# A change to a kernel

A Trainium2 kernel in raw Bass. Each change is traced through the code before it is run; then its result is given, and at the end why.

## The inputs

From the reference program:

~~~python
kernel_name = 'mk_recurrent_d2_jaxref_r8_d5fcc0'
~~~

The reference program's inputs, by name, type and shape:

~~~text
L0_attn_x: float32 [8, 256, 128]
L0_attn_W_in: float32 [256, 128]
L0_attn_W_conv: float32 [128, 1, 4]
L0_attn_b_conv: float32 [128]
L0_attn_W_xproj: float32 [32, 128]
L0_attn_W_dt: float32 [128, 128]
L0_attn_b_dt: float32 [128]
L0_attn_A_log: float32 [128, 16]
L0_attn_ln_gamma: float32 [128]
L0_attn_ln_beta: float32 [128]
L0_attn_W_out: float32 [128, 128]
L0_attn_b_out: float32 [128]
L0_ffn_Wr: float32 [128, 8]
L0_ffn_br: float32 [8]
L0_ffn_ln_g: float32 [128]
L0_ffn_ln_b: float32 [128]
L0_ffn_W1: float32 [8, 128, 512]
L0_ffn_b1: float32 [8, 512]
L0_ffn_W2: float32 [8, 512, 128]
L0_ffn_b2: float32 [8, 128]
L1_attn_in_proj_w: float32 [512, 128]
L1_attn_conv_w: float32 [256, 1, 4]
L1_attn_conv_b: float32 [256]
L1_attn_x_proj_w: float32 [192, 64]
L1_attn_dt_proj_w: float32 [256, 16]
L1_attn_dt_proj_b: float32 [256]
L1_attn_A_log: float32 [256, 16]
L1_attn_Dskip: float32 [256]
L1_attn_out_proj_w: float32 [128, 256]
L1_ffn_w_router: float32 [128, 8]
L1_ffn_w_gating: float32 [128, 8]
L1_ffn_w_gate: float32 [8, 128, 512]
L1_ffn_w_up: float32 [8, 128, 512]
L1_ffn_w_down: float32 [8, 512, 128]
~~~

## The kernel

This version passes the check below. Parts that the changes do not touch are left out, as marked.

~~~python
import concourse.bass as bass
from concourse import mybir
from contextlib import ExitStack
F32 = mybir.dt.float32
F32R = mybir.dt.float32r
ALU = mybir.AluOpType
ACT = mybir.ActivationFunctionType
AXX = mybir.AxisListType.X
B, L, D = 8, 256, 128
NB = 2
T = NB * L
PAIRS = B // NB
TT = T // 128
E, FT = 8, 4
UNITS = E * FT
N = 16
KC = 4
J1 = 2
C1 = J1 * N
Y_BANK, OUT_BANK, HID_BANK, DRIVE_BANK, UP_BANK, DX_BANK, HEAD_BANK = 0, 1, 2, 4, 5, 6, 7
# ... lines 21 to 24 left out
CWR = 2
LATE = 6
LAG1 = 3
# ... lines 28 to 35 left out
BLOCK = 256
BLOCKS = (B * L - E) // BLOCK + E
PACK = dict(w1=FT * 128, w2=FT * D, b1=FT, b2=D)
PACK_COLS = sum(PACK.values())
ROUTE = dict(before=128, iota=NT * E, steps=E * E, blocks=BLOCKS * E, lane=1)
PE0 = {1: "xin", 9: "z", 13: "dt", 15: "row"}
# ... lines 42 to 62 stand in the diff
CH0 = [UNITS * i + (2 * c if i < PAIRS - 1 else int(1.5 * c)) for i in range(PAIRS) for c in range(N)]
CHUNKS1 = [c if c < 8 else c - 1 for c in range(C1)]
SCAN1 = [at + 1 for at in CHUNKS1]
DECAYS1 = [[c for c in range(2, C1) if FT * e + 3 <= SCAN1[c] <= FT * e + 6] for e in range(E)]
PLACE = [k % SIX for k in range(UNITS - FT)] + [0, 1, 4, 5]
SUM_LAG1 = 4
# ... lines 69 to 75 stand in the diff
LAST_SUM_AT = [max(CHUNKS1[group[-1]] + (4 if len(group) > 1 else 3), LATE + 1) for group in LAST_GROUPS]
LAST_Y = [LAST_OF[N * m + N - 1] + 1 for m in range(J1)]
FINISH_Y0 = CHUNKS1[N - 1] + SUM_LAG1 + 1
DVE_TAIL = {36: "y", 39: "yn1 yn2", 42: "shift"}
# ... lines 80 to 104 stand in the diff
PRODUCT_OF = []
for group in GROUPS0:
    free = range(RING_Y if len(group) == 1 else RING_Y - 1)
    PRODUCT_OF.append(min(free, key=lambda k: max([n for n, at in enumerate(PRODUCT_OF) if at == k], default=-1)))
def added(n):
    return sum(1 for group in GROUPS0[:n + 1] if len(group) > 1)
# ... lines 111 to 122 left out
def now(slots, u):
    if isinstance(slots, dict):
        return slots.get(u, "").split()
    return [c for c, at in enumerate(slots) if at == u]
def steps(slots):
    return " ".join(slots.values()).split()
def tile_of(step):
    digits = [c for c in step if c.isdigit()]
    return int(digits[0]) if digits else 0
def pair_tail(own, last, s):
    i, u = divmod(s, UNITS)
# ... lines 134 to 140 stand in the diff
STREAM = [item for e in range(E) for item in ([EXTRA[e]] if e in EXTRA else []) + list(range(FT * e, FT * e + FT))]
assert len(STREAM) % HIDS == 0
def stream_bank(item):
# ... lines 144 to 148 left out
    return earlier[-1] if earlier else None
def added_last(c):
    return sum(1 for group in LAST_GROUPS for k in group[1:] if k < c)
# ... lines 152 to 158 stand in the diff
def freed(k, pair):
    earlier = [n for n in range(k) if PLACE[n] == PLACE[k]]
# ... lines 161 to 164 left out
    return max(n for n in range(UNITS) if PLACE[n] == PLACE[k]) + 1 - UNITS
class Signal:
    def __init__(self, sem, per0, per1, start):
        self.sem, self.per0, self.per1, self.start = sem, per0, per1, start
    def at0(self, i, n):
        return i * self.per0 + n + self.start
    def at1(self, i, n):
        return i * self.per1 + n + self.start + PAIRS * self.per0
class Chain:
    def __init__(self, eng, sem):
        self.eng, self.sem, self.n = eng, sem, 0
# ... lines 176 to 179 left out
def build(nc, x, out, x1, crow, cwrow, sorted_in, sorted_out, w):
    ctx = ExitStack()
    with ctx:
        sb = lambda name, shape, dt=F32: ctx.enter_context(nc.sbuf_tensor(name, shape, dt))
        def tiles(ap):
            return ap.rearrange("p (k d) -> p k d", k=TT)
# ... lines 186 to 205 left out
        xw = sb("xw", [128, 2, T])
        stage = xw
        negA0, negA1 = sb("negA0", [128, N]), sb("negA1", [128, J1 * N])
        half, ones = sb("half", [128, TT]), sb("ones", [128, 1])
        ones128, top_row = sb("ones128", [128, 128]), sb("top_row", [128, 128])
        warm = sb("warm", [128, 1])
        idle = sb("idle", [128, 1])
        xt, xn = sb("xt", [128, TT, D]), sb("xn", [128, TT, D])
        XNP = sb("XNP", [128, NB, KC - 1 + L])
        XNT = XNP[:, :, KC - 1:]
# ... lines 216 to 221 left out
        shift = sb("shift", [128, TT])
        veps_t, rstd_t = sb("veps_t", [128, TT]), sb("rstd_t", [128, TT])
# ... lines 224 to 231 left out
        lg, lexp = sb("lg", [128, 2 * TT, E]), sb("lexp", [128, 2 * TT, E])
        lmax, lsum, linv = sb("lmax", [128, 2 * TT]), sb("lsum", [128, 2 * TT]), sb("linv", [128, 2 * TT])
        cw = sb("cw", [128, TT, E])
        cwT = sb("cwT", [E, T])
# ... lines 236 to 240 left out
        XH, XL, XR = sb("XH", [128, T], F32R), sb("XL", [128, T], F32R), sb("XR", [128, T])
# ... lines 242 to 255 left out
        cwb = sb("cwb", [128, CWR, T])
# ... lines 257 to 273 left out
        yT, ynT = xd, xd[:, 1, :]
        xr, so = sb("xr", [128, TT, D]), sb("so", [128, TT, D])
        yn = so
# ... lines 277 to 311 left out
        head_read = sig("head_read", len(BANK0), len(BANK1))
# ... lines 313 to 326 left out
        xw_ready, silu_ready, up_ps = sig("xw_ready", 0, E), sig("silu_ready", 0, UNITS, 2), sig("up_ps", 0, UNITS, FT + 1)
        yfT_ready, yf_ps, tg_ready, g_ready = sig("yfT_ready", 0, 1), sig("yf_ps", 0, 1), sig("tg_ready"), sig("g_ready", 1, 1, 2)
        yT_ready, y_ps, yn_ready, ynT_ps, ynT_ready = sig("yT_ready", 1, J1), sig("y_ps", 1, 0), sig("yn_ready", 1, 0), sig("ynT_ps", 1, 0), sig("ynT_ready", 1, 0)
        tshift_ready = sig("tshift_ready", 1, 0, 0)
        tvar_ready, trstd_ready = sig("tvar_ready", 1, 0), sig("trstd_ready", 1, 0)
        yz_ready = sig("yz_ready", 0, J1)
        s_ps, s_read, gated, out_ready = sig("s_ps"), sig("s_read", 1, 0), sig("gated"), sig("out_ready")
# ... lines 334 to 336 left out
        def so_tile(i):
            return tiles(wu[:, i, :]) if i < 2 else so[:, :, :]
        def tail_bank(i):
            return bank[Y_BANK if i == PAIRS - 1 else UP_BANK]
# ... lines 341 to 347 left out
        def by_batch(ap):
            return ap.rearrange("p (b l) -> p b l", b=NB)
        def use0(signal, j, step):
            return signal.sem, signal.at0(j, BANK0.index(step) + 1)
        def use1(signal, j, step):
            return signal.sem, signal.at1(j, bank_order(j).index(step) + 1)
        def in0(i):
            return lambda signal, n: signal.at0(i, n)
# ... lines 356 to 361 left out
        def first_pair(j):
            return isinstance(j, int) and j == 0
        def over_e(ap):
            return ap.rearrange("p (k a) -> p k a", a=1).to_broadcast((128, ap.shape[1], E))
        def col0(name, k=0):
            return vec0[:, V0[name] + k:V0[name] + k + 1]
# ... lines 368 to 370 left out
        def _(sp):
# ... lines 372 to 405 left out
            def send_rows(j, layer, m):
                sp.wait_ge(*(use0(head_read, j, "row") if layer == 0 else use1(head_read, j, f"row{m}")))
# ... lines 408 to 422 left out
            def load_cw(j, e):
                if j == 0 and e == 0:
                    sp.wait_ge(state_used.sem, state_used.at0(0, max(g for g in range(PAIRS * N) if CB_OF[g] == ROWS) + 1))
                if j > 0 or e >= CWR:
                    sp.wait_ge(xw_ready.sem, xw_ready.at1(j, e - CWR + 1))
# ... lines 428 to 430 left out
                sp.dma_start(cwb[:, e % CWR, :], src).then_inc(cw_in[e % CWR].sem, 16)
            def send_cw(j):
                sp.wait_ge(*use1(head_read, j, "cwT"))
                sp.dma_start(cwrow[j % 2, :, :], cwT[:, :]).then_inc(cw_out.sem, 16)
            def send_out(i, layer):
                at = out_ready.at0 if layer == 0 else out_ready.at1
                sp.wait_ge(out_ready.sem, at(i, 1))
                sp.dma_start(tokens(x1 if layer == 0 else out, i), so_tile(i) if layer == 0 else so[:, :, :]).then_inc(x_out.sem, 16)
            def load_residual(i, layer):
                at = out_ready.at0 if layer == 0 else out_ready.at1
                sp.wait_ge(out_ready.sem, at(i, 0))
                sp.dma_start(xr[:, :, :], tokens(x if layer == 0 else x1, i)).then_inc(r_in.sem, 16)
# ... lines 443 to 460 left out
            for s in range(PAIRS * UNITS):
# ... lines 462 to 471 left out
                for step in now(ACT10 if i == PAIRS - 1 else ACT0, u):
# ... lines 473 to 476 left out
                    if step in ("row0", "row1"):
                        send_rows(0, 1, int(step[3]))
                if s == UP_AT[-1] + 2:
                    load_residual(0, 0)
                for j in now(GATED_AT, s - 3):
                    send_out(j, 0)
                    load_residual(j + 1, 0)
# ... lines 484 to 490 stand in the diff
                    load_wu(0)
                    load_wu(1)
                if s == DOWN_AT[-1] + 6:
                    sp.wait_ge(blk_down.sem, blk_down.at0(0, BLOCKS))
                for e in range(E):
                    if s == (DOWN_AT[-1] + 6 + e if e < 6 else 3 * UNITS + 2 + e):
# ... lines 497 to 499 left out
            for i in range(PAIRS):
# ... lines 501 to 507 left out
                    load_x(1)
                    load_cw(0, 1)
# ... lines 510 to 516 stand in the diff
                        load_residual(i, 1)
                    for step in ([] if last else now(ACT1, u)):
                        if step == "cwT":
                            send_cw(i + 1)
                        if step in ("row0", "row1"):
# ... lines 522 to 532 left out
        def _(dve):
# ... lines 534 to 542 left out
            def variance(means, var, var_sig):
# ... lines 544 to 547 left out
                v.tensor_scalar(var, means[:, :, 1], EPS, None, ALU.add).then_inc(var_sig.sem, 1)
# ... lines 549 to 596 left out
            def route_slots():
# ... lines 598 to 618 left out
                v.tensor_scalar(rows_of[:, :], owner_f[:, :], r_lane, None, ALU.add).then_inc(rows_of_ready.sem, 1)
# ... lines 620 to 631 left out
            def head0(name, j):
# ... lines 633 to 636 left out
                if name == "xs":
                    dve.wait_ge(th_ready.sem, th_ready.at0(j, 1))
                    dve.wait_ge(dx_ready.sem, dx_ready.at0(j, 0))
                    v.scalar_tensor_tensor(out=xs[:, 0, :], in0=th[:, :], scalar=1.0, in1=conv[:, 0, :],
                                           op0=ALU.add, op1=ALU.mult).then_inc(xs_ready.sem, 1)
                if name == "zx":
                    dve.wait_ge(*use0(head_ps, j, "z"))
                    dve.wait_ge(xs_ready.sem, xs_ready.at0(j, 1))
                    v.tensor_tensor(xs[:, 1, :], xs[:, 0, :], bank[HEAD_BANK][:, :], ALU.mult).then_inc(head_read.sem, 1)
# ... lines 646 to 649 left out
            def form_delta(at, k, m, tiles_, decayed):
# ... lines 651 to 653 left out
                v.tensor_tensor(delta[:, k, :], sp_x[:, m, :], sp_l[:, m, :], ALU.add).then_inc(delta_ready.sem, 1)
# ... lines 655 to 663 left out
            def scan0(g):
# ... lines 665 to 668 left out
                v.tensor_tensor_scan(state[:, g % RING, :], place0(g), drive, 0.0, ALU.mult, ALU.add).then_inc(state_ready.sem, 1)
# ... lines 670 to 680 left out
            def scan(at, c):
# ... lines 682 to 684 left out
                v.tensor_tensor_scan(state[:, c % RING, :], decay[:, PLACE[c], :], drive, 0.0,
                                     ALU.mult, ALU.add).then_inc(state_ready.sem, 1)
            def tail(i, name):
                if name == "y":
                    dve.wait_ge(summed.sem, summed.at0(0, SUMMED_BY[i]))
                    v.tensor_tensor(yT[:, 0, :], x_tile(i), bank[Y_BANK][:, :], ALU.add).then_inc(yT_ready.sem, 1)
                if name == "yn1":
                    dve.wait_ge(y_ps.sem, y_ps.at0(i, 1))
# ... lines 693 to 698 stand in the diff
                        dve.wait_ge(yn_ready.sem, yn_ready.at0(i, 0))
                    v.scalar_tensor_tensor(out=shift_t[:, :], in0=mv_t[:, :, 0], scalar=-1.0, in1=rstd_t[:, :],
                                           op0=ALU.mult, op1=ALU.mult).then_inc(tshift_ready.sem, 1)
            def gate0(i):
                dve.wait_ge(tg_ready.sem, tg_ready.at0(i, 1))
                v.scalar_tensor_tensor(out=tg[:, :, :], in0=tg[:, :, :], scalar=1.0, in1=got, op0=ALU.add, op1=ALU.mult).then_inc(g_ready.sem, 1)
            def gated0(i):
                dve.wait_ge(g_ready.sem, g_ready.at0(i, 1))
                dve.wait_ge(s_read.sem, s_read.at0(i, 1))
                for k in range(TT):
                    here = so_tile(i)[:, k, :]
                    last = v.scalar_tensor_tensor(out=here, in0=tg[:, k, :], scalar=hp[:, TT * i + k:TT * i + k + 1], in1=here,
                                                  op0=ALU.mult, op1=ALU.mult)
                last.then_inc(gated.sem, 1)
            def slot0(s):
# ... lines 714 to 723 left out
                for k, name in pair_tail(DVE_TAIL, DVE_TAIL_LAST, s):
                    tail(k, name)
                for e in now(SPLIT_LOW_AT, s):
                    split_low(e)
                for k in now(GATE_AT, s):
                    gate0(k)
                for k in now(GATED_AT, s):
                    gated0(k)
# ... lines 732 to 739 stand in the diff
                    dve.wait_ge(x_in.sem, x_in.at1(j, 16))
                    row_sums(xt)
                if name == "var1":
                    variance(mv, veps[:, :], var_ready)
                if name == "xn":
                    dve.wait_ge(xn_ready.sem, xn_ready.at1(j, 0))
                    dve.wait_ge(rstd_ready.sem, rstd_ready.at1(j, 1))
                    v.scalar_tensor_tensor(out=shift[:, :], in0=mv[:, :, 0], scalar=-1.0, in1=rstd[:, :],
                                           op0=ALU.mult, op1=ALU.mult).then_inc(shift_ready.sem, 1)
                if name == "lmax":
                    dve.wait_ge(*use1(head_ps, j, "logits"))
                    lps = bank[HEAD_BANK][:, 0:2 * TT * E].rearrange("p (k e) -> p k e", e=E)
                    step(v.tensor_reduce(lmax[:, :], lps, AXX, ALU.max))
                    v.tensor_tensor(lg[:, :, :], lps, over_e(lmax[:, :]), ALU.subtract).then_inc(head_read.sem, 1)
                if name == "soft1":
                    dve.wait_ge(lexp_ready.sem, lexp_ready.at1(j, 1))
                    step(v.tensor_reduce(lsum[:, :], lexp[:, :, :], AXX, ALU.add))
                    step(v.reciprocal(linv[:, :], lsum[:, :]))
                    step(v.tensor_tensor(lexp[:, :, :], lexp[:, :, :], over_e(linv[:, :]), ALU.mult))
                if name == "soft2":
                    step(v.tensor_tensor(cw[:, :, :], lexp[:, 0:TT, :], lexp[:, TT:, :], ALU.mult))
                    step(v.tensor_reduce(lsum[:, 0:TT], cw[:, :, :], AXX, ALU.add))
                    step(v.tensor_scalar(lsum[:, 0:TT], lsum[:, 0:TT], 1e-9, None, ALU.add))
                if name == "soft3":
                    step(v.reciprocal(linv[:, 0:TT], lsum[:, 0:TT]))
                    v.tensor_tensor(cw[:, :, :], cw[:, :, :], over_e(linv[:, 0:TT]), ALU.mult).then_inc(choice_ready.sem, 1)
                if name in ("rest0", "rest1"):
                    rounding(m, sp_u_ready.at1(j, m + 1))
                if name == "low":
                    low1(j)
                if name == "del0":
                    form_delta(lambda signal, n: signal.at1(j, n), 0, 0, J1, decay_ready.at0(PAIRS - 1, 0) if first_pair(j) else decay_ready.at1(j, -N))
            def low1(i):
                dve.wait_ge(xh_ready.sem, xh_ready.at1(i, 1))
                v.tensor_tensor(by_batch(XL[:, :]), XNT, by_batch(XH[:, :].bitcast(F32)), ALU.subtract).then_inc(xl_ready.sem, 1)
# ... lines 775 to 779 left out
            def finish_y(i, m):
                dve.wait_ge(kept_ready.sem, kept_ready.at1(i, 1))
                if i == PAIRS - 1:
                    dve.wait_ge(summed.sem, summed.at0(0, len(GROUPS0) + LAST_Y[m]))
                    v.tensor_tensor(yT[:, m, :], xd[:, m, :], bank[HEAD_BANK][:, :], ALU.add).then_inc(yT_ready.sem, 1)
                else:
                    dve.wait_ge(group_ready.sem, group_ready.at1(i, m + 1))
                    v.tensor_tensor(yT[:, m, :], xd[:, m, :], product[:, m, :], ALU.add).then_inc(yT_ready.sem, 1)
                if m == 1:
                    dve.wait_ge(yT_ready.sem, yT_ready.at1(i, 2))
                    dve.wait_ge(yz_ready.sem, yz_ready.at1(i, 1))
# ... lines 791 to 797 stand in the diff
                        form_drive(at, c, c // N, J1)
                    scan(at, c)
# ... lines 800 to 805 left out
                if u > 0:
                    for c in now(CHUNKS1, u)[:1]:
# ... lines 808 to 813 stand in the diff
                    for name in now(DVE1, u):
                        head1(name, i + 1)
            def late1(i, u):
                if u < 2:
                    finish_hidden(i, UNITS - 2 + u)
                if u == 3:
                    finish_y(i, 1)
                if u == 5:
                    dve.wait_ge(tg_ready.sem, tg_ready.at1(i, 1))
                    v.scalar_tensor_tensor(out=g[:, :, :], in0=tg[:, :, :], scalar=1.0, in1=tiles(bank[mixture_bank(i)][:, :]),
                                           op0=ALU.add, op1=ALU.mult).then_inc(g_ready.sem, 1)
                if u == 5:
                    dve.wait_ge(g_ready.sem, g_ready.at1(i, 1))
                    dve.wait_ge(s_ps.sem, s_ps.at1(i, 1))
                    dve.wait_ge(x_out.sem, x_out.at1(i, 0))
                    v.tensor_tensor(so[:, :, :], g[:, :, :], tiles(bank[Y_BANK][:, :]), ALU.mult).then_inc(gated.sem, 1)
            first_late = lambda u: late0(PAIRS - 1, u)
            v.memset(half[:, :], -0.5).then_inc(setup_dve.sem, 1)
            v.memset(yfT[:, :], 0.0).then_inc(zero_ready.sem, 1)
            v.memset(ones[:, :], 1.0).then_inc(setup_dve.sem, 1)
# ... lines 834 to 840 left out
            for k in range(SIX):
                v.memset(by_batch(decay[:, k, :])[:, :, 0:1], 0.0).then_inc(setup_dve.sem, 1)
# ... lines 843 to 869 left out
            route_choice()
            head0("delta", 0)
# ... lines 872 to 881 stand in the diff
            for u in range(LATE, UNITS):
                slot1(PAIRS - 1, u)
            for u in range(LATE):
                late1(PAIRS - 1, u)
        @block.gpsimd
        def _(pool):
# ... lines 888 to 893 left out
            def root(var, out_, var_at, sig_var, done):
                pool.wait_ge(sig_var.sem, var_at)
                p.tensor_tensor(out_, var, half[:, :], ALU.pow).then_inc(done.sem, 1)
# ... lines 897 to 914 left out
            def fetch(i):
                if i == 0:
                    for k in range(2):
                        pool.wait_ge(blk_out_done[k].sem, blk_out_done[k].at0(0, 16 * len(range(k, BLOCKS, 2))))
# ... lines 919 to 929 left out
            def head1(name, j):
                if name == "var1":
                    root(veps[:, :], rstd[:, :], var_ready.at1(j, 1), var_ready, rstd_ready)
                if name in ("less0", "less1"):
                    m = int(name[4])
                    log_less(m, sp_c_ready.at1(j, m + 1))
            def multiply1(i, c):
# ... lines 937 to 944 left out
                if k == 0:
                    if i == 0:
                        pool.wait_ge(summed.sem, summed.at0(0, len(GROUPS0)))
# ... lines 948 to 959 left out
            def multiply_last(c):
# ... lines 961 to 965 left out
                group, here = LAST_GROUPS[n], product[:, n % PRODS, :]
                if c == group[0]:
                    if n < PRODS:
                        pool.wait_ge(yT_ready.sem, yT_ready.at1(i - 1, n + 1))
                    else:
                        pool.wait_ge(summed.sem, summed.at0(0, len(GROUPS0) + n - PRODS + 1))
                    p.tensor_tensor(here, state[:, c % RING, :], cs, ALU.mult).then_inc(state_used.sem, 1)
                else:
# ... lines 974 to 979 left out
                    p.tensor_tensor(here, here, addend, ALU.add).then_inc(last_ready.sem, 1)
# ... lines 981 to 1004 left out
            def fold_conv():
# ... lines 1006 to 1011 left out
                p.tensor_tensor(w_x, w_x, xw[:, 0, 0:J1 * 128], ALU.mult).then_inc(cv_ready.sem, 1)
            def slot0(s):
# ... lines 1014 to 1025 left out
                for k in now(GATHER_AT, s):
                    fetch(k)
                for k in now(GATED_AT, s - 1):
                    add_residual(so_tile(k), in0(k))
            def add_residual(tile, at):
                pool.wait_ge(gated.sem, at(gated, 1))
# ... lines 1032 to 1045 stand in the diff
                    weigh_tokens(i, 0)
                if u == 0:
                    weigh_tokens(i, 1)
                for c in now(CHUNKS1, u - 1):
                    multiply1(i, c)
                if u > 0 and late:
                    late(u)
                at = in1(i)
                if u == LATE + 2:
# ... lines 1055 to 1058 left out
                    p.tensor_tensor(delta[:, 1, :], sp_x[:, 1, :], sp_l[:, 1, :], ALU.add).then_inc(delta_ready.sem, 1)
# ... lines 1060 to 1073 left out
            first_late = lambda u: late0(PAIRS - 1, u)
# ... lines 1075 to 1080 left out
            second_root(2)
            second_root(3)
            fold_conv()
# ... lines 1084 to 1093 stand in the diff
            for u in range(LATE, UNITS):
                slot1(PAIRS - 1, u)
            for u in range(LATE):
                late1(PAIRS - 1, u)
        @block.scalar
        def _(act):
# ... lines 1100 to 1123 left out
            def softplus(src, m, bdt, at_x, at_delta, at_l):
# ... lines 1125 to 1127 left out
                a.activation(sp_x[:, m, :], src[:, :], ACT.Relu, bias=bdt).then_inc(head_read.sem, 1)
# ... lines 1129 to 1131 left out
            def head0(name, j):
                if name == "xin":
                    act.wait_ge(*use0(head_ps, j, "xin"))
                    a.activation(xpad[:, 0, :, KC - 1:], by_batch(hb[:, :]), ACT.Copy).then_inc(head_read.sem, 1)
# ... lines 1136 to 1147 left out
                if name == "row":
                    act.wait_ge(*use0(head_ps, j, "row"))
                    act.wait_ge(rows_out[0].sem, rows_out[0].at0(j, 0))
                    a.activation(rows[:, 0, :], hb[0:96, :], ACT.Copy).then_inc(head_read.sem, 1)
            def head1(name, j):
                m = tile_of(name)
                if name == "xn":
# ... lines 1155 to 1157 left out
                    for k in range(TT):
                        last = a.activation(xn[:, k, :], xt[:, k, :], ACT.Identity, bias=shift[:, k:k + 1], scale=rstd[:, k:k + 1])
                    last.then_inc(xn_ready.sem, 1)
                if name == "xnT":
# ... lines 1162 to 1167 stand in the diff
                    act.wait_ge(kept_ready.sem, kept_ready.at1(j, 0))
                    act.wait_ge(dx_ready.sem, dx_ready.at1(j, 0 if m == 1 or first_pair(j) else -1))
                    a.activation(xs[:, m, :], extra_bank(j, f"xi{m}"), ACT.Silu, bias=col1("bconv", m)).then_inc(head_read.sem, 1)
                if name == "xr":
                    act.wait_ge(yT_ready.sem, yT_ready.at1(j, 0 if first_pair(j) else -1))
                    act.wait_ge(xw_ready.sem, xw_ready.at1(j, 0))
                    a.activation(by_batch(XR[:, :]), XNT, ACT.Copy).then_inc(xr_ready.sem, 1)
                if name == "lexp":
                    act.wait_ge(*use1(head_read, j, "logits"))
                    a.activation(lexp[:, 0:TT, :], lg[:, 0:TT, :], ACT.Exp)
                    a.activation(lexp[:, TT:, :], lg[:, TT:, :], ACT.Exp, scale=1.0 / GATE_TEMP).then_inc(lexp_ready.sem, 1)
                if name in ("sz0", "sz1"):
                    act.wait_ge(*use1(head_ps, j, f"z{m}"))
                    act.wait_ge(kept_ready.sem, kept_ready.at1(j, 0))
                    a.activation(sz[:, m, :], extra_bank(j, f"z{m}"), ACT.Silu).then_inc(head_read.sem, 1)
                if name == "cwT":
                    act.wait_ge(*use1(head_ps, j, "cwT"))
                    act.wait_ge(cw_out.sem, cw_out.at1(j, 0))
                    a.activation(cwT[:, :], head_bank(j, "cwT")[0:E, :], ACT.Copy).then_inc(head_read.sem, 1)
                if name in ("row0", "row1"):
                    act.wait_ge(*use1(head_ps, j, name))
                    act.wait_ge(rows_out[m].sem, rows_out[m].at1(j, 0))
                    a.activation(rows[:, m, :], head_bank(j, name)[0:96, :], ACT.Copy).then_inc(head_read.sem, 1)
# ... lines 1191 to 1197 stand in the diff
                    for c in range(2):
                        form_decay(j, c)
                if name in ("dt0", "dt1"):
                    act.wait_ge(*use1(head_ps, j, name))
                    softplus(head_bank(j, name), m, col1("bdt", m), sp_x_ready.at1(j, 0), delta_ready.at1(j, 0), sp_l_ready.at1(j, 0))
            def hand_over1(i):
                act.wait_ge(*use1(head_read, i, "xnT"))
                act.wait_ge(hid_ps.sem, hid_ps.at1(i, 0))
                a.activation(by_batch(XH[:, :]), XNT, ACT.Copy).then_inc(xh_ready.sem, 1)
            def keep(i):
                act.wait_ge(*use1(head_read, i, "xi1"))
                act.wait_ge(s_ps.sem, s_ps.at1(i, 0))
                for m in range(J1):
                    a.activation(xd[:, m, :], xs[:, m, :], ACT.Identity, scale=col1("dskip", m))
                act.wait_ge(*use1(head_read, i, "z1"))
# ... lines 1213 to 1227 left out
            def turn_in(b):
# ... lines 1229 to 1231 left out
                a.activation(blk_xT[:, b % 2, :], bank[HID_BANK][:, 0:BLOCK], ACT.Identity, bias=col0("lnb"), scale=col0("lng")).then_inc(blk_xT_ready.sem, 1)
# ... lines 1233 to 1244 left out
            def tanh0(i):
                act.wait_ge(got_in.sem, got_in.at0(i, 16 * TT))
                act.wait_ge(hp_ready.sem, hp_ready.at0(0, 1))
                act.wait_ge(gated.sem, gated.at0(i, 0))
# ... lines 1249 to 1270 left out
            def tail(i, name):
                if name == "yn":
                    if i == PAIRS - 1:
                        act.wait_ge(x_out.sem, x_out.at0(i, 0))
                    act.wait_ge(tshift_ready.sem, tshift_ready.at0(i, 1))
                    for k in range(TT):
                        last = a.activation(so_tile(i)[:, k, :], tiles(tail_bank(i)[:, :])[:, k, :], ACT.Identity,
                                            bias=shift_t[:, k:k + 1], scale=rstd_t[:, k:k + 1])
                    last.then_inc(yn_ready.sem, 1)
                if name == "ynT":
                    act.wait_ge(ynT_ps.sem, ynT_ps.at0(i, 1))
                    a.activation(ynT, tail_bank(i)[:, :], ACT.Identity, bias=col0("bet"), scale=col0("gam")).then_inc(ynT_ready.sem, 1)
                if name == "s":
                    act.wait_ge(s_ps.sem, s_ps.at0(i, 1))
                    a.activation(so_tile(i), tiles(tail_bank(i)[:, :]), ACT.Copy).then_inc(s_read.sem, 1)
# ... lines 1286 to 1291 stand in the diff
                a.activation(sg[:, PLACE[u], :], bank[stream_bank(u)][:, :], ACT.Silu).then_inc(silu_ready.sem, 1)
            def slot1(i, u, head=None, j=None, late=None):
                e = u // FT
                if u == 0 and late is first_late:
                    act.wait_ge(g_ready.sem, g_ready.at0(PAIRS, 0))
                if u == 0 and late:
                    late(u)
                if u % FT == 0:
                    if e in EXTRA and i + 1 < PAIRS:
                        head1({"x": "xs", "z": "sz"}[EXTRA[e][0]] + EXTRA[e][-1], i + 1)
                    for f in range(FT):
                        silu(i, u + f)
                    if u > 0 and late:
                        late(u)
                    for c in DECAYS1[e]:
                        form_decay(i, c)
                elif late:
                    late(u)
                if u == LATE:
                    keep(i)
                if i + 1 < PAIRS:
                    for name in now(ACT1, u):
                        head1(name, i + 1)
            def late1(i, u):
                if u == 2:
                    act.wait_ge(down_done.sem, down_done.at1(i, UNITS))
                    a.activation(yfT[:, :], bank[OUT_BANK][:, :], ACT.Copy).then_inc(yfT_ready.sem, 1)
                if u == 4:
                    act.wait_ge(yf_ps.sem, yf_ps.at1(i, 1))
                    a.activation(tg[:, :, :], tiles(bank[mixture_bank(i)][:, :]), ACT.Tanh, scale=0.5).then_inc(tg_ready.sem, 1)
            first_late = lambda u: late0(PAIRS - 1, u)
            act.wait_ge(early_in.sem, early_in.at0(0, 16))
            a.activation(negA0[:, :], vec0[:, V0["alog"]:V0["alog"] + N], ACT.Exp)
            a.activation(negA1[:, :], vec1[:, V1["alog"]:V1["alog"] + J1 * N], ACT.Exp).then_inc(setup_act.sem, 1)
# ... lines 1326 to 1338 left out
            a.activation(lexp0, lg0, ACT.Exp).then_inc(lexp0_ready.sem, 1)
            head0("row", 0)
            head0("ln", 0)
            for g in range(AHEAD):
# ... lines 1343 to 1352 stand in the diff
            for u in range(LATE, UNITS):
                slot1(PAIRS - 1, u)
            for u in range(LATE):
                late1(PAIRS - 1, u)
        @block.tensor
        def _(pe):
# ... lines 1359 to 1371 left out
            def logits(q):
# ... lines 1373 to 1377 left out
            def rank():
# ... lines 1379 to 1381 left out
                t.matmul(bank[UP_BANK][:, NT * E:2 * NT * E], ones128[:, :], onehot, start=True, stop=True).then_inc(rank_ps.sem, 1)
            def head0(name, j):
                pe.wait_ge(head_read.sem, head_read.at0(j, BANK0.index(name)))
# ... lines 1385 to 1423 left out
            def head_free(j, name):
# ... lines 1425 to 1430 left out
                pe.wait_ge(head_read.sem, head_read.at1(j, order.index(same[-1]) + 1 if same else 0))
# ... lines 1432 to 1447 left out
            def head1(name, j):
                item = name[:3] if name[:2] == "xi" else name
                if item not in BANK1:
                    return
                if name in ("xi0", "xi1", "xi0a", "xi1a", "z0", "z1"):
                    extra_free(j, item)
                elif item not in EXTRA.values():
                    head_free(j, name)
                if name == "xnT":
                    if not first_pair(j):
                        pe.wait_ge(g_ready.sem, g_ready.at1(j, -1))
                    pe.wait_ge(xn_ready.sem, xn_ready.at1(j, 1))
                    transposes(hb, lambda k: xn[:, k, :], head_ps)
                if name in ("xi0", "xi0a"):
                    pe.wait_ge(*use1(head_read, j, "xnT"))
                    if first_pair(j):
                        pe.wait_ge(cv_ready.sem, cv_ready.at0(0, 1))
                if name in ("xi0", "xi1"):
                    project(j, name, range(KC))
                if name in ("xi0a", "xi1a"):
                    project(j, name, range(KC // 2))
                if name in ("xi0b", "xi1b"):
                    project(j, name, range(KC // 2, KC))
                if name in ("z0", "z1"):
                    m = J1 + int(name[-1])
                    t.matmul(by_batch(extra_bank(j, name)), w_in1[:, 128 * m:128 * m + 128], XNT, start=True, stop=True).then_inc(head_ps.sem, 1)
                if name == "logits":
                    for k in range(2 * TT):
                        kind, tile = k // TT, k % TT
                        last = t.matmul(hb[:, E * k:E * k + E], xn_tile(tile),
                                        w_r1[:, E * kind:E * kind + E], start=True, stop=True)
                    last.then_inc(head_ps.sem, 1)
                if name == "cwT":
                    pe.wait_ge(choice_ready.sem, choice_ready.at1(j, 1))
                    for k in range(TT):
                        last = t.transpose(head_bank(j, name)[0:E, 128 * k:128 * k + 128], cw[:, k, :], ident[:, :])
                    last.then_inc(head_ps.sem, 1)
                m = int(name[-1]) if name[-1] in "01" else 0
                if name in ("row0", "row1"):
                    pe.wait_ge(*use1(head_read, j, f"xi{m}"))
                    head_product(head_bank(j, name)[0:96, :], w_row1[:, 96 * m:96 * m + 96], xs[:, m, :])
                if name in ("dt0", "dt1"):
                    pe.wait_ge(*use1(head_read, j, f"row{m}"))
                    head_product(head_bank(j, name)[:, :], w_dt1[32:64, 128 * m:128 * m + 128], rows[32:64, m, :])
# ... lines 1492 to 1496 left out
            def sum_product(n):
                group = GROUPS0[n]
# ... lines 1499 to 1506 left out
            def sum_last(n):
                group = LAST_GROUPS[n]
                if n == 0:
                    pe.wait_ge(g_ready.sem, g_ready.at1(PAIRS - 1, 0))
                    pe.wait_ge(head_read.sem, head_read.at1(PAIRS, 0))
                if n == LAST_Y[0]:
                    pe.wait_ge(yT_ready.sem, yT_ready.at1(PAIRS - 1, 1))
                if len(group) == 1:
                    pe.wait_ge(state_used.sem, state_used.at1(PAIRS - 1, group[0] + 1))
                else:
                    pe.wait_ge(last_ready.sem, last_ready.at0(0, added_last(group[-1] + 1)))
                t.matmul(bank[HEAD_BANK][:, :], ident[:, :], product[:, n % PRODS, :], start=(n in (0, LAST_Y[0])),
                         stop=(n + 1 in LAST_Y)).then_inc(summed.sem, 1)
            def gate1(i, u):
                e, f = u // FT, u % FT
                if u == 0:
                    pe.wait_ge(xl_ready.sem, xl_ready.at1(i, 1))
                    if first_pair(i):
                        pe.wait_ge(*use1(head_read, 0, "cwT"))
# ... lines 1526 to 1532 left out
                else:
                    pe.wait_ge(*use1(head_read, i + 1, before))
                three_passes(bank[stream_bank(u)][:, :], e, f, True).then_inc(hid_ps.sem, 1)
            def tail(i, name):
                if name == "y":
                    pe.wait_ge(yT_ready.sem, yT_ready.at0(i, 1))
                    if i == 0:
                        pe.wait_ge(slot_ready.sem, slot_ready.at0(0, 1))
                    if 0 < i < PAIRS - 1:
                        pe.wait_ge(s_read.sem, s_read.at0(i, 0))
                    transposes(tail_bank(i), lambda k: yT[:, 0, 128 * k:128 * k + 128], y_ps)
                if name == "yn":
                    pe.wait_ge(yn_ready.sem, yn_ready.at0(i, 1))
                    transposes(tail_bank(i), lambda k: so_tile(i)[:, k, :], ynT_ps)
                if name == "s":
                    pe.wait_ge(ynT_ready.sem, ynT_ready.at0(i, 1))
                    for k in range(TT):
                        dst = tail_bank(i)[:, 128 * k:128 * k + 128]
                        t.matmul(dst, ynT[:, 128 * k:128 * k + 128], w_out0[:, :], start=True, stop=False)
                        last = t.matmul(dst, top_row[:, :], bout[:, :], start=False, stop=True)
                    last.then_inc(s_ps.sem, 1)
# ... lines 1554 to 1569 left out
            def transpose_mixture(i, at, last_read):
                pe.wait_ge(yfT_ready.sem, at(yfT_ready, 1))
                pe.wait_ge(head_read.sem, last_read)
# ... lines 1573 to 1576 left out
            def up1(i, u):
                e, f = u // FT, u % FT
                if f == 0:
                    pe.wait_ge(xw_ready.sem, xw_ready.at1(i, e + 1))
                if u == 0:
                    pe.wait_ge(s_read.sem, s_read.at0(PAIRS - 1, 0))
                    pe.wait_ge(wu_in.sem, wu_in.at0(0, 16 * E))
                if up_before(i, u) is None:
# ... lines 1585 to 1591 stand in the diff
            def down1(i, u):
                if u == 0:
                    if i == 0:
                        pe.wait_ge(head_read.sem, head_read.at1(1, 0))
# ... lines 1596 to 1601 left out
            def slot1(i, u, head=None, j=None, late=None):
                if u == 0 and late:
                    late(u)
# ... lines 1605 to 1607 left out
                        gate1(i, u + k)
                if u % FT == FT - 1 and u + 1 < UNITS:
                    for k in range(1 if more and (u + 1) // FT in EXTRA else 2):
# ... lines 1611 to 1622 stand in the diff
                if i + 1 < PAIRS:
                    for name in now(PE1, u):
                        head1(name, i + 1)
# ... lines 1626 to 1628 left out
            def late1(i, u):
# ... lines 1630 to 1638 left out
                if u == 4:
                    pe.wait_ge(yz_ready.sem, yz_ready.at1(i, J1))
                    pe.wait_ge(hid_ready.sem, hid_ready.at1(i, UNITS + (SPARED - 1 if i + 1 < PAIRS else 0)))
# ... lines 1642 to 1645 left out
                    last.then_inc(s_ps.sem, 1)
# ... lines 1647 to 1653 left out
            logits(1)
            turn(2)
            turn(3)
            logits(2)
            logits(3)
            head0("dt", 0)
            head0("row", 0)
            pe.wait_ge(late_in.sem, late_in.at0(0, 16 * 3))
# ... lines 1662 to 1671 stand in the diff
            for u in range(LATE, UNITS):
                slot1(PAIRS - 1, u)
            for u in range(LATE):
# ... lines 1675 to 1747 left out
~~~

## The check

Each version is built for the chip and then run in the instruction-level simulator with its race detector on. The run must end, and the outputs must be finite and agree with the reference within bounds. A version can fail by a data race, a semaphore race, a deadlock, NaN or inf, wrong values, a read of memory that it has not written, or a refusal by the build. The simulator fills memory that was never written with NaN and refuses most reads of bytes that still belong to an earlier tile.

## Change 1, to the kernel above

~~~diff
--- before.py
+++ after.py
@@ -42,21 +42,21 @@
 ACT0 = {2: "xin", 8: "th", 14: "dt", 16: "row", 19: "ln"}
 DVE0 = {4: "tap1", 5: "tap2", 6: "tap3", 9: "xs", 11: "zx", 17: "rest", 21: "delta"}
 POOL0 = {18: "less"}
-PE10 = {4: "xnT", 7: "logits xi0", 8: "xi1", 9: "z0", 10: "z1", 13: "row0", 14: "row1", 16: "dt0", 17: "dt1", 18: "cwT"}
-ACT10 = {3: "xn", 5: "xnT", 9: "lexp", 11: "xs0 xs1 sz0 sz1", 14: "row0", 15: "row1", 17: "dt0", 18: "dt1", 19: "cwT", 20: "hand",
-         22: "ln", 28: "xr", 29: "dec0"}
-DVE10 = {0: "stat1", 1: "var1", 2: "xn", 8: "lmax", 11: "soft1", 12: "soft2", 13: "soft3", 19: "rest0", 20: "rest1",
-         22: "low", 25: "del0"}
-POOL10 = {1: "var1", 20: "less0", 21: "less1"}
+PE10 = {5: "xnT", 8: "logits xi0", 9: "xi1", 10: "z0", 11: "z1", 14: "row0", 15: "row1", 17: "dt0", 18: "dt1", 19: "cwT"}
+ACT10 = {4: "xn", 6: "xnT", 10: "lexp", 12: "xs0 xs1 sz0 sz1", 15: "row0", 16: "row1", 18: "dt0", 19: "dt1", 20: "cwT", 21: "hand",
+         23: "ln", 29: "dec0"}
+DVE10 = {1: "stat1", 2: "var1", 3: "xn", 9: "lmax", 12: "soft1", 13: "soft2", 14: "soft3", 20: "rest0", 21: "rest1",
+         23: "low", 26: "del0"}
+POOL10 = {2: "var1", 21: "less0", 22: "less1"}
 BANK_OF10 = dict(xnT=7, logits=7, xi0=2, xi1=3, z0=1, z1=7, row0=2, row1=3, dt0=1, dt1=7, cwT=2)
 EXTRA = {3: "xi0", 4: "xi1", 5: "z0", 6: "z1"}
 PE1 = {6: "xnT", 8: "logits", 9: "xi0a", 10: "xi0b", 13: "row0 xi1a", 14: "xi1b", 15: "cwT", 17: "dt0", 18: "z0",
-       21: "row1", 22: "z1", 23: "dt1"}
-ACT1 = {5: "xn", 7: "xnT", 10: "lexp", 14: "row0", 17: "cwT", 19: "dt0", 22: "row1", 25: "dt1", 27: "ln", 29: "hand xr",
+       20: "row1", 22: "dt1 z1"}
+ACT1 = {5: "xn", 7: "xnT", 10: "lexp", 14: "row0", 15: "cwT", 19: "dt0", 21: "row1", 23: "dt1", 26: "ln", 29: "hand xr",
         30: "dec0"}
-DVE1 = {1: "stat1", 2: "var1", 4: "xn", 9: "lmax", 11: "soft1", 12: "soft2", 13: "soft3", 21: "rest0", 26: "rest1",
+DVE1 = {1: "stat1", 2: "var1", 4: "xn", 9: "lmax", 11: "soft1", 12: "soft2", 13: "soft3", 21: "rest0", 24: "rest1",
         29: "del0", 30: "low"}
-POOL1 = {2: "var1", 21: "less0", 27: "less1"}
+POOL1 = {2: "var1", 22: "less0", 25: "less1"}
 XW_SLOT = 30
 SPARED = 4
 FIRST_GATES = [125, 127]
@@ -69,7 +69,7 @@
 GROUP_OF = [2 if i in (1,) else 1 for i in range(PAIRS)]
 GROUPS0 = [list(range(N * i + k, N * i + k + GROUP_OF[i])) for i in range(PAIRS) for k in range(0, N, GROUP_OF[i])]
 GROUP0 = {g: n for n, group in enumerate(GROUPS0) for g in group}
-SUM0_AT = [CH0[group[-1]] + (3 if len(group) == 1 else 4) for group in GROUPS0]
+SUM0_AT = [CH0[group[-1]] + (4 if len(group) > 1 else max(3, 5 - group[0] % N) if group[0] >= N else 3) for group in GROUPS0]
 PRODS = 2
 LAST_GROUPS = [list(range(k, k + 4)) for k in range(0, 28, 4)] + [[28, 29], [30], [31]]
 LAST_OF = {c: n for n, group in enumerate(LAST_GROUPS) for c in group}
@@ -80,25 +80,25 @@
 PE_TAIL = {37: "y", 44: "yn", 46: "s"}
 POOL_TAIL = {40: "yn2"}
 ACT_TAIL = {43: "yn", 45: "ynT", 47: "s"}
-DVE_TAIL_LAST = {27: "y", 29: "yn1 yn2", 31: "shift"}
-PE_TAIL_LAST = {28: "y"}
-POOL_TAIL_LAST = {29: "yn2"}
-ACT_TAIL_LAST = {}
-ACT_LATE0 = {0: "yn", 1: "ynT", 3: "s"}
-PE_LATE0 = {0: "yn", 2: "s"}
+DVE_TAIL_LAST = PE_TAIL_LAST = POOL_TAIL_LAST = ACT_TAIL_LAST = {}
+FIRST_LATE = 10
+DVE_LATE0 = {0: "y", 3: "yn1 yn2", 5: "shift", 7: "ynT", 9: "s gated"}
+PE_LATE0 = {1: "y", 6: "yn", 8: "s"}
+POOL_LATE0 = {4: "yn2", 9: "out"}
+ACT_LATE0 = {5: "yn"}
 BY_ACT = 2
 SCATTER_AT = [k // 4 for k in range(NT)]
-UP_AT = [12 + 4 * b for b in range(BLOCKS)]
+UP_AT = [20 + 3 * b if b < 4 else 17 + 4 * b for b in range(BLOCKS)]
 TURN_AT, TURN_IN_AT = [at - 2 for at in UP_AT], [at - 1 for at in UP_AT]
 RELU_AT, DOWN_AT, TAKE_AT = ([at + lag for at in UP_AT] for lag in (1, 3, 4))
 PACK_AT, LOAD_AT, STORE_AT = ([at + lag for at in UP_AT] for lag in (-6, -5, 6))
 PACKS = 3
 SPLIT_AT = [30 + 8 * e for e in range(E)]
 SPLIT_LOW_AT = [at + 4 for at in SPLIT_AT]
-GATHER_AT = [76, 84, 92, 112]
-TANH_AT = [81, 89, 98, 117]
-GATE_AT = [83, 91, 101, 119]
-GATED_AT = [84, 92, 112]
+GATHER_AT = [80, 88, 96, 115]
+TANH_AT = [85, 93, 102, 120]
+GATE_AT = [87, 95, 104, 122]
+GATED_AT = [88, 96, 114]
 AHEAD = 4
 FIRST_DVE = 5
 SUMMED_BY = [GROUP0[N * i + N - 1] + 1 for i in range(PAIRS)]
@@ -134,7 +134,7 @@
     found = [(i, name) for name in now(last, u)] if i == PAIRS - 1 else []
     return ([(i - 1, name) for name in now(own, u + UNITS)] if i > 0 else []) + found
 BANK0 = "xin z dt row".split()
-BANK1 = "xnT logits xi0 row0 xi1 cwT dt0 z0 row1 z1 dt1".split()
+BANK1 = "xnT logits xi0 row0 xi1 cwT dt0 z0 row1 dt1 z1".split()
 BANK10 = list(BANK_OF10)
 def bank_order(j):
     return BANK10 if j == 0 else BANK1
@@ -152,7 +152,7 @@
 def mixture_bank(i):
     return OUT_BANK if i == PAIRS - 1 else HEAD_BANK
 def up_bank(i, u):
-    return Y_BANK if u % 2 == 0 and (u >= LATE or i > 0 and u < SPARED) else UP_BANK
+    return Y_BANK if u % 2 == 0 and (u >= (LATE if i else FIRST_LATE) or i > 0 and u < SPARED) else UP_BANK
 def up_before(i, u):
     earlier = [k for k in range(u) if up_bank(i, k) == up_bank(i, u)]
     return earlier[-1] if earlier else None
@@ -484,7 +484,7 @@
                 if s == GATED_AT[0] + 5:
                     load_x(0)
                 for e in range(2, E):
-                    if s == UNITS + 16 + e:
+                    if s == 3 * UNITS + 4 + e:
                         load_wu(e)
                 if s == GATED_AT[1] + 8:
                     sp.wait_ge(x_out.sem, x_out.at0(2, 0))
@@ -510,7 +510,7 @@
                 for u in range(UNITS):
                     if u == LATE + 1 and i + 2 < PAIRS:
                         load_x(i + 2)
-                    if u == LATE:
+                    if u == (LATE if i else FIRST_LATE):
                         send_out(i - 1 if i else PAIRS - 1, int(i > 0))
                         if i == PAIRS - 1:
                             sp.wait_ge(x_out.sem, x_out.at0(PAIRS, 0))
@@ -693,6 +693,14 @@
                     row_sums(tiles(tail_bank(i)[:, :]))
                 if name == "yn2":
                     variance(mv_t, veps_t[:, :], tvar_ready)
+                if name == "ynT":
+                    dve.wait_ge(ynT_ps.sem, ynT_ps.at0(i, 1))
+                    v.tensor_scalar(ynT, tail_bank(i)[:, :], col0("gam"), col0("bet"), ALU.mult, ALU.add).then_inc(ynT_ready.sem, 1)
+                if name == "s":
+                    dve.wait_ge(s_ps.sem, s_ps.at0(i, 1))
+                    v.tensor_copy(so_tile(i), tiles(tail_bank(i)[:, :])).then_inc(s_read.sem, 1)
+                if name == "gated":
+                    gated0(i)
                 if name == "shift":
                     dve.wait_ge(trstd_ready.sem, trstd_ready.at0(i, 1))
                     if i > 0:
@@ -732,8 +740,8 @@
                 for name in now(DVE10 if i == PAIRS - 1 else DVE0, u):
                     (head1 if i == PAIRS - 1 else head0)(name, 0 if i == PAIRS - 1 else i + 1)
             def late0(i, u):
-                if u == LATE - 1:
-                    gated0(i)
+                for name in now(DVE_LATE0, u):
+                    tail(i, name)
             def head1(name, j):
                 m = tile_of(name)
                 if name == "stat1":
@@ -791,7 +799,7 @@
                     v.tensor_tensor(yT[:, 1, :], yT[:, 1, :], szm[:, 1, :], ALU.mult).then_inc(yz_ready.sem, 1)
             def slot1(i, u, head=None, j=None, late=None):
                 at = in1(i)
-                if late:
+                if late and late is not first_late:
                     late(u)
                 for k, c in enumerate(now(CHUNKS1, u - 1)):
                     if k > 0:
@@ -808,6 +816,8 @@
                         if c == N:
                             form_dx(at, 1, 1, 1, N)
                         form_drive(at, c, c // N, J1)
+                if late is first_late:
+                    late(u)
                 if u == FINISH_Y0:
                     finish_y(i, 0)
                 if i + 1 < PAIRS:
@@ -872,10 +882,10 @@
             route_slots()
             for s in range(PAIRS * UNITS):
                 slot0(s)
-            for u in range(LATE):
+            for u in range(FIRST_LATE):
                 slot1(0, u, late=first_late)
             for i in range(PAIRS - 1):
-                for u in range(LATE, UNITS):
+                for u in range(LATE if i else FIRST_LATE, UNITS):
                     slot1(i, u, head1, i + 1)
                 for u in range(LATE):
                     slot1(i + 1, u, late=lambda u: late1(i, u))
@@ -1032,14 +1042,22 @@
                 pool.wait_ge(r_in.sem, at(r_in, 16))
                 p.tensor_tensor(tile, tile, xr[:, :, :], ALU.add).then_inc(out_ready.sem, 1)
             def late0(i, u):
-                if u == LATE - 1:
-                    add_residual(so_tile(i), in0(i))
+                for name in now(POOL_LATE0, u):
+                    if name == "yn2":
+                        root(veps_t[:, :], rstd_t[:, :], tvar_ready.at0(i, 1), tvar_ready, trstd_ready)
+                    if name == "out":
+                        add_residual(so_tile(i), in0(i))
             def weigh_tokens(i, e):
-                if e == 0:
+                if e == 0 and first_pair(i):
+                    pool.wait_ge(*use1(head_read, i, "xnT"))
+                if e == (2 if first_pair(i) else 0):
                     pool.wait_ge(xr_ready.sem, xr_ready.at1(i, 1))
                 pool.wait_ge(cw_in[e % CWR].sem, cw_in[e % CWR].at1(i, 16 * (e // CWR + 1)))
                 pool.wait_ge(up_ps.sem, up_ps.at1(i, FT * (e - 1)))
-                p.tensor_tensor(xw[:, e % 2, :], XR[:, :], cwb[:, e % CWR, :], ALU.mult).then_inc(xw_ready.sem, 1)
+                if first_pair(i) and e < 2:
+                    p.tensor_tensor(by_batch(xw[:, e % 2, :]), XNT, by_batch(cwb[:, e % CWR, :]), ALU.mult).then_inc(xw_ready.sem, 1)
+                else:
+                    p.tensor_tensor(xw[:, e % 2, :], XR[:, :], cwb[:, e % CWR, :], ALU.mult).then_inc(xw_ready.sem, 1)
             def slot1(i, u, head=None, j=None, late=None):
                 if u == 0 and late is first_late:
                     pool.wait_ge(wl_ready.sem, wl_ready.at0(0, E))
@@ -1084,10 +1102,10 @@
             head0("less", 0)
             for s in range(PAIRS * UNITS):
                 slot0(s)
-            for u in range(LATE):
+            for u in range(FIRST_LATE):
                 slot1(0, u, late=first_late)
             for i in range(PAIRS - 1):
-                for u in range(LATE, UNITS):
+                for u in range(LATE if i else FIRST_LATE, UNITS):
                     slot1(i, u, head1, i + 1)
                 for u in range(LATE):
                     slot1(i + 1, u, late=lambda u: late1(i, u))
@@ -1162,6 +1180,8 @@
                     act.wait_ge(*use1(head_ps, j, "xnT"))
                     act.wait_ge(xr_ready.sem, xr_ready.at1(j, 0))
                     act.wait_ge(xl_ready.sem, xl_ready.at1(j, 0))
+                    if j == 1:
+                        act.wait_ge(xw_ready.sem, xw_ready.at1(0, 2))
                     a.activation(XNT, by_batch(hb[:, :]), ACT.Copy).then_inc(head_read.sem, 1)
                 if name in ("xs0", "xs1"):
                     act.wait_ge(*use1(head_ps, j, f"xi{m}"))
@@ -1191,7 +1211,8 @@
                 if name == "ln":
                     act.wait_ge(sp_c_ready.sem, sp_c_ready.at1(j, J1))
                     a.activation(sp_l[:, :, :], sp_u[:, :, :], ACT.Ln).then_inc(sp_l_ready.sem, 1)
-                    a.activation(warm[:, :], ones[:, :], ACT.Exp)
+                    if first_pair(j):
+                        a.activation(warm[:, :], ones[:, :], ACT.Exp)
                 if name == "hand":
                     hand_over1(j)
                 if name == "dec0":
@@ -1286,6 +1307,8 @@
             def late0(i, u):
                 for name in now(ACT_LATE0, u):
                     tail(i, name)
+                if u == 2:
+                    head1("xr", 0)
             def silu(i, u):
                 act.wait_ge(hid_ps.sem, hid_ps.at1(i, u + 1))
                 act.wait_ge(hid_ready.sem, hid_ready.at1(i, freed(u, i)))
@@ -1343,10 +1366,10 @@
                 decay0(g)
             for s in range(PAIRS * UNITS):
                 slot0(s)
-            for u in range(LATE):
+            for u in range(FIRST_LATE):
                 slot1(0, u, late=first_late)
             for i in range(PAIRS - 1):
-                for u in range(LATE, UNITS):
+                for u in range(LATE if i else FIRST_LATE, UNITS):
                     slot1(i, u, head1, i + 1)
                 for u in range(LATE):
                     slot1(i + 1, u, late=lambda u: late1(i, u))
@@ -1585,7 +1608,7 @@
                     pe.wait_ge(hid_ready.sem, hid_ready.at1(i, 0))
                 else:
                     pe.wait_ge(hid_ready.sem, hid_ready.at1(i, up_before(i, u) + 1))
-                if u == LATE:
+                if u == (LATE if i else FIRST_LATE):
                     pe.wait_ge(s_read.sem, s_read.at1(i, 0))
                     pe.wait_ge(gated.sem, gated.at1(i, 0))
                 t.matmul(bank[up_bank(i, u)][:, :], wu[:, e, 128 * f:128 * f + 128], xw[:, e % 2, :], start=True, stop=True).then_inc(up_ps.sem, 1)
@@ -1611,12 +1634,14 @@
                         gate1(i, u + 1 + k)
                 if u > LAG1:
                     down1(i, u - LAG1)
-                if u > 0 and late:
+                if u > 0 and late and u <= LAG1:
                     late(u)
                 if u == LAG1:
                     down1(i, u - LAG1)
                 if u > 0:
                     up1(i, u - 1)
+                if late and u > LAG1:
+                    late(u)
                 if u == UNITS - 1 and more:
                     gate1(i + 1, 0)
                     gate1(i + 1, 1)
@@ -1662,10 +1687,10 @@
             rank()
             for s in range(PAIRS * UNITS):
                 slot0(s)
-            for u in range(LATE):
+            for u in range(FIRST_LATE):
                 slot1(0, u, late=lambda u: late0(PAIRS - 1, u))
             for i in range(PAIRS - 1):
-                for u in range(LATE, UNITS):
+                for u in range(LATE if i else FIRST_LATE, UNITS):
                     slot1(i, u, head1, i + 1)
                 for u in range(LATE):
                     slot1(i + 1, u, late=lambda u: late1(i, u))
~~~

### Trace

1. Hunks in diff order.
 - Slot tables: the layer-1 pair-0 head (`PE10`, `ACT10`, `DVE10`, `POOL10`) moves one slot later and `xr` leaves `ACT10`. `PE1`, `ACT1`, `DVE1` and `POOL1` are reshuffled.
 - `SUM0_AT`: the first sums of pairs 2 and 3 come later (Y_BANK).
 - Tail tables: the last layer-0 tail moves wholly into `late0`, over `FIRST_LATE = 10` slots. `UP_AT`, `GATHER_AT`, `TANH_AT`, `GATE_AT` and `GATED_AT` shift.
 - `BANK1`: `dt1` and `z1` swap.
 - `up_bank`: Y_BANK is withheld from pair 0 until unit 10.
 - SP: `load_wu` moves to slots 102 to 107, `send_out(3, 0)` to u = 10.
 - DVE: `ynT`, `s` and `gated` steps are added; `late` comes after the drive.
 - Pool: `late0` follows a table; `weigh_tokens` reads XNT for pair 0 and e < 2.
 - ACT: `xnT` for j = 1 waits on `xw_ready`; `ln` warms only for pair 0; `late0` does `xr` at u = 2.
 - PE: `up1` waits at unit 10; `late(u)` moves after `up1` for u > 3.
 - The loops of DVE, Pool, ACT and PE run `slot1(0, u, late=...)` for u = 0..9.

2. Sums. `CH0[32]` = 64, so the sum is at 64+5 = 69, then 66+4 = 70, then 68+3 = 71. Pair 3 gives 96+5 = 101, 97+4 = 101, 99+3 = 102, and last 118+3 = 121. Pair 1's last is 62+4 = 66 and pair 2's last is 97. The order stays monotone and all sums precede slot 128, where DVE now does "y". This holds.

3. Blocks. BLOCKS = 2040//256 + 8 = 15. `UP_AT` = 20, 23, 26, 29, 33, ..., 73. Could pack 3 overwrite pack 0 too early with `PACKS = 3`? Pack 3 falls at 29-6 = 23 and down 0 at 20+3 = 23, the same slot. The waits are in lines left out. A counted wait there would meet down 0 without needing anything later than slot 23. The last store is at 79 and the gather at 80, where `fetch(0)` waits on `blk_out_done`. Nothing fails in printed lines.

4. XNT read by Pool. `weigh_tokens(0, 0)` waits on `use1(head_read, 0, "xnT")`, which ACT increments when it writes XNT. The next writer is ACT's `xnT` for j = 1, which waits on `xw_ready.at1(0, 2)`, so both direct reads are over. XR is written at ACT u = 2 and read from e = 2 after `xr_ready.at1(0, 1)`. Closed both ways.

5. New DVE operands. `v.tensor_scalar(ynT, tail_bank(i)...)` reads PSUM as its one tensor and takes two fp32 [128,1] columns. `v.tensor_copy` goes from PSUM to SBUF. The Trainium skill's PSUM page allows VectorE one tensor input from PSUM, and that is met.

6. Bank order. With pair 0 in UP_BANK for units 0 to 9, `up1(0, u)` waits on `hid_ready.at1(0, u)`. Unit 10 is the first in Y_BANK and waits on `s_read.at1(0, 0)` and `gated.at1(0, 0)`. Those come from DVE slot 9, while PE reaches unit 10 in slot 11. The bank is guarded.

7. Tail chain, by slot. DVE 0 y; PE 1 transposes; DVE 3 statistics; Pool 4 root; DVE 5 shift; ACT 5 yn; PE 6 yn; DVE 7 ynT; PE 8 s; DVE 9 s and gated; Pool 9 out. Each link points forward. The open question is what the other work on each queue needs from this chain.

8. yT and ynT share bytes with xd: `yT, ynT = xd, xd[:, 1, :]`. The writer of xd for layer 1 is ACT's `keep(i)`, called by the unchanged `if u == LATE: keep(i)`, thus at ACT slot 6 for i = 0. It opens with `act.wait_ge(s_ps.sem, s_ps.at1(i, 0))`. With one increment per pair, `at1(0, 0)` = 0 + 0 + 0 + 4*1 = 4. Layer 0 produces s_ps through `tail(i, "s")`: pairs 0 to 2 give 3, and pair 3 gives the fourth. In the old tables that was PE slot 2. Now it is `PE_LATE0` slot 8. No race follows, but ACT stands at slot 6 until PE gets through slot 8's late part.

9. Can PE get there? PE `slot1` at u = 8 first runs the gates printed as `gate1(i, u + k)`, then `down1(0, 5)`, then `up1(0, 7)`, and only then `late(8)`, by the new `if late and u > LAG1`. At u = 7 (7 % 4 == 3) it issues `range(2)`: gates 8 and 9. Each expert has 4 gates, so gates 10 and 11 are what remains for u = 8, ahead of `late(8)`.

10. What do the gates wait for? Gate outputs go to `stream_bank(u)`. Banks 2 and 3 are the only room between HID_BANK = 2 and DRIVE_BANK = 4, and `silu_ready` has start 2, which agrees with two banks. STREAM has 36 items with the first extra at expert 3, so item 10 reuses item 8's bank. Gate 10 must follow ACT's read of gate 8. The waits themselves are in left-out lines 1526 to 1532. Without one, gate 10 would overwrite an unread bank, so the passing kernel must have it.

11. When does ACT read gate 8? `slot1` on ACT runs `silu(i, u + f)` for f = 0..3 only when u % 4 == 0. Slot 4 covers units 4 to 7 and slot 8 covers 8 to 11. Gates 8 and 9 need silus 6 and 7, done in slot 4. Gate 10 needs silu 8, in ACT slot 8, after slot 6's `keep(0)`.

12. The ring: ACT `keep(0)` waits s_ps = 4; PE's fourth s_ps is behind gate 10; gate 10 waits silu 8; silu 8 is behind `keep(0)`. Both queues are in order. Could anything else raise s_ps? Its other source is PE `late1` at u = 4, long after. Could `keep` be skipped for pair 0? All ten first slots call `slot1(0, u, late=first_late)`, and the `keep` line has no condition but u == LATE. The old s at slot 2 never met this.

13. Remaining places. `BANK1` now has dt1 before z1. `PE1` slot 22 is "dt1 z1", and ACT does dt1 at 23 and z1 at expert 6's slot 24, so the order agrees. Rests and lesses (24, 25, ln 26) stay ordered. SP's `send_out(3, 0)` at u = 10 waits on Pool slot 9, which is never reached.

14. Weighing: the new memory accesses looked at carry waits. The ring in step 12 does not depend on timing. Its only unprinted link is the two-bank gate wait, supported by the bank constants and the start value. The forecast is that the run stops with ACT at `keep(0)` and PE at gate 10 of the first layer-1 pair.

Verdict before the run: it deadlocks (chance of passing: 6 in 100).

### Result

The version deadlocked.

~~~text
DeadlockException: Deadlock detected!
simulate(): machine quiescent with 42 timeline(s) still parked — deadlock:
  core 0 I-1944: parked on SemWait { wait: SyncWait { sync_type: semaphore, id: 225, ant_name: Some("up_ps"), wait_mode: sem_ge_imm, wait_value: Some(13), wait_reg: None }, receive_overhead_ns: 11 }
  core 0 I-387: parked on SemWait { wait: SyncWait { sync_type: semaphore, id: 242, ant_name: Some("out_ready"), wait_mode: sem_ge_imm, wait_value: Some(5), wait_reg: None }, receive_overhead_ns: 0 }
  core 0 I-4222: parked on SemWait { wait: SyncWait { sync_type: semaphore, id: 241, ant_name: Some("gated"), wait_mode: sem_ge_imm, wait_value: Some(5), wait_reg: None }, receive_overhead_ns: 8 }
  core 0 I-5871: parked on SemWait { wait: SyncWait { sync_type: semaphore, id: 239, ant_name: Some("s_ps"), wait_mode: sem_ge_imm, wait_value: Some(5), wait_reg: None }, receive_overhead_ns: 8 }
  core 0 I-7579: parked on SemWait { wait: SyncWait { sync_type: semaphore, id: 224, ant_name: Some("silu_ready"), wait_mode: sem_ge_imm, wait_value: Some(11), wait_reg: None }, receive_overhead_ns: 29 }
[cut]
~~~

## Trying a fix

Step 12's ring: `s_ps` 5 is `keep(0)`, `silu_ready` 11 is gate 10; `up_ps`, `gated` and `out_ready` are likely followers. The message is cut. `keep(0)` must follow `FIRST_LATE`. Separately, `15: "cwT"` precedes `xs1`, against `BANK1`'s order.

~~~diff
--- before.py
+++ after.py
@@ -53,5 +53,5 @@
 PE1 = {6: "xnT", 8: "logits", 9: "xi0a", 10: "xi0b", 13: "row0 xi1a", 14: "xi1b", 15: "cwT", 17: "dt0", 18: "z0",
        20: "row1", 22: "dt1 z1"}
-ACT1 = {5: "xn", 7: "xnT", 10: "lexp", 14: "row0", 15: "cwT", 19: "dt0", 21: "row1", 23: "dt1", 26: "ln", 29: "hand xr",
+ACT1 = {5: "xn", 7: "xnT", 10: "lexp", 14: "row0", 17: "cwT", 19: "dt0", 21: "row1", 23: "dt1", 26: "ln", 29: "hand xr",
         30: "dec0"}
 DVE1 = {1: "stat1", 2: "var1", 4: "xn", 9: "lmax", 11: "soft1", 12: "soft2", 13: "soft3", 21: "rest0", 24: "rest1",
@@ -1331,5 +1331,5 @@
                 elif late:
                     late(u)
-                if u == LATE:
+                if u == (LATE if i else FIRST_LATE):
                     keep(i)
                 if i + 1 < PAIRS:
~~~

ACT now reaches silus 8 to 11 before `keep(0)`, so PE passes gate 10 and issues the fourth `s`. `keep(0)` in slot 10 still precedes `xs0` in slot 12 and `FINISH_Y0` at 19. With `cwT` at 17, `head_read` again counts `xi1` before `cwT`, so a gate waiting for `xi1` cannot overtake ACT's read. The counts stay unchanged. Left-out waits on `kept_ready` or aliased buffers remain the risk; passing is likelier than not. Chance of passing: 72 in 100.

The patched version passed the check.

The run confirms that the two edits together end the stop and lay bare no further fault; it was a simulator run, not one on a chip. Moving `keep(0)` cures the cycle. The patch gives up the kernel's early slot of `keep(0)` and change 1's early slot of cwT. Neither edit was tested alone, so the cwT fault is not proven. Slot 16 would also put cwT behind xs1. That the other three waits are followers rests partly on left-out lines.

## Why change 1 failed

The rule comes from the code: a wait must not stand ahead of work that its own producer needs. Before the change "s" stood in PE slot 2, ahead of gate 10, so `keep` could wait in slot 6. A chip would hang too: the Trainium skill's TensorE page calls ACT strict FIFO and says PE pulls only LDWEIGHTS ahead.

The trace in hindsight. The forecast was right, and by the real cause: steps 8 to 12 find the cycle.

Step 8 is false in "`at1(0, 0)` = 0 + 0 + 0 + 4*1 = 4": it drops `self.start`, and the message shows 5. The missing increment is still the fourth. The step is also false in that `keep` "opens with" the wait on `s_ps`: its first line waits on `head_read` for xi1, and the `s_ps` wait is the second. Step 1 is false in that the whole pair-0 head "moves one slot later": `dec0` stays at 29 in `ACT10`. Its "`late` comes after the drive" holds on DVE for `first_late` alone; any other `late` still runs first in the slot. Step 13 is false in "Pool slot 9, which is never reached": the parked wait for gated 5 fits `add_residual` of pair 3, in Pool's slot 9, so Pool got there and stopped.

Step 13 also missed an order in its "Remaining places": change 1 moves cwT in `ACT1` from 17 to 15, ahead of xs1 in expert 4's slot 16, while `BANK1` still counts xi1 before cwT. A wait on `head_read` for xi1 could then be met by the read of cwT. The patched version puts cwT back at 17; the failing run stopped before reaching that place.

Step 10 rested on left-out gate waits; silu_ready 11 settles that doubt, since it equals the start of 2 plus nine silus. Step 14 is false in calling that wait the "only unprinted link": the lines that place `gate1(i, u + k)` in its slots, 1605 to 1607, are left out too. Step 3 also rested on left-out lines; the deadlock comes after the blocks, and the patched version passed with the same block tables.

To carry over. When a producing step moves to a later slot on one in-order queue, list every wait on its semaphore on the other queues, and check that nothing queued behind such a wait is needed before the moved step.
